# A change to a kernel

A Trainium2 kernel in raw Bass. Each change is traced through the code before it is run; then its result is given, and at the end why.

## The inputs

From the reference program:

~~~python
kernel_name = 'mk_macaron_d1_jaxref_r8_023bc1'
_drawn_inputs = setup_inputs
def setup_inputs(seed: int=0):
    np.random.seed(seed)
    _w = jnp.asarray
    def _L0_attn_setup():
        import jax, jax.numpy as jnp
        import numpy as np
        KEY_DIM = 16
        key = jax.random.key(seed)
        k1, k2, k3, k4, k5 = jax.random.split(key, 5)
        B, N, D, H, KD, VD = (2, 256, 128, 16, 16, 64)
        return {'x': jax.random.normal(k1, (B, N, D), dtype=jnp.float32), 'query_proj': jax.random.normal(k2, (H, KD, D), dtype=jnp.float32) * 0.02, 'key_proj': jax.random.normal(k3, (H, KD, D), dtype=jnp.float32) * 0.02, 'value_proj': jax.random.normal(k4, (H, VD, D), dtype=jnp.float32) * 0.02, 'output_proj': jax.random.normal(k5, (D, H, VD), dtype=jnp.float32) * 0.02}
    _L0_attn_in = _L0_attn_setup()
    def _L0_ffn_setup():
        import jax, jax.numpy as jnp
        import numpy as np
        NS, L, H = (8, 256, 128)
        M, E, K = (512, 8, 2)
        EPS = 1e-09
        key = jax.random.key(seed)
        ks = jax.random.split(key, 5)
        s = 0.02
        return {'x': jax.random.normal(ks[0], (NS, L, H), jnp.float32), 'Wr': jax.random.normal(ks[1], (H, E), jnp.float32) * s, 'br': jnp.zeros((E,), jnp.float32), 'W1': jax.random.normal(ks[2], (E, H, M), jnp.float32) * s, 'b1': jnp.zeros((E, M), jnp.float32), 'W2': jax.random.normal(ks[3], (E, M, H), jnp.float32) * s, 'b2': jnp.zeros((E, H), jnp.float32)}
    _L0_ffn_in = _L0_ffn_setup()
    _d = {'L0_attn_x': _L0_attn_in['x'], 'L0_attn_query_proj': _L0_attn_in['query_proj'], 'L0_attn_key_proj': _L0_attn_in['key_proj'], 'L0_attn_value_proj': _L0_attn_in['value_proj'], 'L0_attn_output_proj': _L0_attn_in['output_proj'], 'L0_ffn_Wr': _L0_ffn_in['Wr'], 'L0_ffn_br': _L0_ffn_in['br'], 'L0_ffn_W1': _L0_ffn_in['W1'], 'L0_ffn_b1': _L0_ffn_in['b1'], 'L0_ffn_W2': _L0_ffn_in['W2'], 'L0_ffn_b2': _L0_ffn_in['b2']}
    _x0 = _d['L0_attn_x']
    _d['L0_attn_x'] = jax.random.normal(jax.random.fold_in(jax.random.key(seed), 1), (2, 1024, 128), dtype=_x0.dtype)
    del _x0
    return _d
def setup_inputs(seed=0):
    import zlib
    import numpy as np
    out = dict(_drawn_inputs(seed))
    spreads = {'L0_ffn_br': (0.0, 0.1), 'L0_ffn_b1': (0.0, 0.469), 'L0_ffn_b2': (0.0, 0.1)}
    factors = {'L0_attn_query_proj': 8.0,
     'L0_attn_key_proj': 8.0,
     'L0_attn_value_proj': 8.0,
     'L0_attn_output_proj': 8.0}
    for name, (base, spread) in spreads.items():
        noise = np.random.default_rng([zlib.crc32(name.encode()), seed]).standard_normal(out[name].shape)
        drawn = base * np.exp(spread * noise) if base else spread * noise
        out[name] = jnp.asarray(drawn.astype(out[name].dtype))
    for name, factor in factors.items():
        out[name] = (out[name] * factor).astype(out[name].dtype)
    return out
~~~

## The kernel

This version passes the check below. Parts that the changes do not touch are left out, as marked.

~~~python
import concourse.bass as bass
from concourse import mybir
from contextlib import ExitStack
F32 = mybir.dt.float32
F32R = mybir.dt.float32r
ALU = mybir.AluOpType
ACT = mybir.ActivationFunctionType
AX = mybir.AxisListType
P = 128
D = 128
B, N = 2, 1024
TOK = B * N
NT = TOK // P
GR = TOK // 512
TPG = NT // GR
E, M = 8, 512
MC = M // P
H, KD, VD = 16, 16, 64
QUAD = 4
QUADS = H // QUAD
MT = N // P
LN_EPS = 1e-5
EPS = 1e-9
SCALE = float(KD) ** -0.5
PARTS = 4
C_ID, C_PRI = 0, P
C_W = P + E
def macaron_kernel(nc, x, cst, wqk, wv, wo, wr, br, w1, b1, w2, b2, out):
    ctx = ExitStack()
    with ctx:
        def sem(name):
            return ctx.enter_context(nc.semaphore(name))
        def sb(name, shape, dt, stack=ctx):
            return stack.enter_context(nc.sbuf_tensor(name, shape, dt))
        ps = ctx.enter_context(nc.psum_tensor("ps", [P, 8 * 512], F32))
        def bank(b, n=1):
            return ps[:, b * 512:(b + n) * 512]
# ... lines 38 to 79 left out
        RING = 4
        att = ExitStack()
        V = sb("V", [P, NT, H * VD], F32, att)
# ... lines 83 to 107 left out
        qkd = nc.dram_tensor("qk_parts", [2, H, 2, KD, TOK], F32, kind="Internal").ap()
        gd = [nc.dram_tensor(f"gates{f}", [P, P], F32, kind="Internal").ap() for f in range(2)]
# ... lines 110 to 130 left out
        def back_bank(n, g):
            return g % 2 if n.k == 2 else (4, 5, 0, 1)[g]
        def back_pe(pe, n, g):
            if n.k == 2 and g >= 2:
                pe.wait_ge(n.res, g - 1)
            for t in range(TPG):
                at = (g * TPG + t) * P
                last = nc.tensor.transpose(bank(back_bank(n, g))[:, t * P:(t + 1) * P], n.src[:, at:at + P], ident)
            last.then_inc(n.back, 1)
        def residual_dve(dve, n, g):
            dve.wait_ge(n.back, g + 1)
            xg = xt[:, g * TPG:(g + 1) * TPG, :]
            nc.vector.tensor_tensor(xg, xg, bank(back_bank(n, g)).rearrange("p (t d) -> p t d", d=D),
                                    ALU.add).then_inc(n.res, 1)
        def forward_pe(pe, n, g):
            pe.wait_ge(n.xn, g + 1)
            if g >= 2:
                pe.wait_ge(n.lo, g - 1)
            for t in range(TPG):
                last = nc.tensor.transpose(bank(6 + g % 2)[:, t * P:(t + 1) * P], xn[:, g % 2, t, :], ident)
            last.then_inc(n.fwd, 1)
        def norm_pe(pe, n, F):
            for g in range(GR + 1):
                if n.k == 2 and g < 2:
                    pe.wait_ge(s_sum, B * QUADS * OUTS + SUM0 - 1 + g)
                    back_pe(pe, n, g + 2)
                if g < GR:
                    forward_pe(pe, n, g)
                if g > 0:
                    logits_pe(pe, F, g - 1)
        def high_act(act, n, g):
            cols = slice(g * 512, (g + 1) * 512)
            act.wait_ge(n.fwd, g + 1)
            if n.k != 1:
                nc.scalar.activation(xf[:, cols], bank(6 + g % 2), ACT.Copy).then_inc(n.x32, 1)
            nc.scalar.activation(xhi[:, cols], bank(6 + g % 2), ACT.Copy).then_inc(n.hi, 1)
        def norm_act(act, n):
            for g in range(GR):
                high_act(act, n, g)
        def norm_pool(pool, n):
            for g in range(GR):
                r = rstd[:, g * TPG:(g + 1) * TPG]
                pool.wait_ge(n.mv, g + 1)
                nc.gpsimd.tensor_scalar(r, mv[:, g * TPG:(g + 1) * TPG, 1], LN_EPS, None, ALU.add).then_inc(n.eps, 1)
                pool.wait_ge(n.eps, g + 1)
                nc.gpsimd.tensor_tensor(r, r, mhalf[:, :], ALU.pow).then_inc(n.rstd, 1)
# ... lines 177 to 189 left out
        def scaled_dve(dve, n, g):
            dve.wait_ge(n.rstd, g + 1)
            if g >= 2:
                dve.wait_ge(n.fwd, g - 1)
            for t in range(TPG):
                a = g * TPG + t
                last = nc.vector.tensor_scalar(xn[:, g % 2, t, :], xt[:, a, :], mv[:, a, 0:1], rstd[:, a:a + 1],
                                               ALU.subtract, ALU.mult)
            last.then_inc(n.xn, 1)
        def low_dve(dve, n, g):
            cols = slice(g * 512, (g + 1) * 512)
            dve.wait_ge(n.hi, g + 1)
            nc.vector.tensor_tensor(xlo[:, cols], bank(6 + g % 2), xhi[:, cols].bitcast(F32),
                                    ALU.subtract).then_inc(n.lo, 1)
        def norm_dve(dve, n):
            done = 2 if n.k == 2 else 0
            for g in range(done, GR + 2):
                if g < GR:
                    statistics_dve(dve, n, g)
                if done <= g - 1 < GR:
                    scaled_dve(dve, n, g - 1)
                if g >= 2:
                    low_dve(dve, n, g - 2)
# ... lines 213 to 240 left out
        SKEW = 3
        def load_expert(q, F, e, u):
            q.dma_start(w1raw[:, u, :], w1[bass.ds(e, 1), :, :].rearrange("a p n -> (a p) n")).then_inc(F.w[u], 16)
            q.dma_start(w2raw[:, u, :], w2[bass.ds(e, 1), :, :].rearrange("a p n -> (a p) n")).then_inc(F.w[u], 16)
        def load_gates(q, F, e, u):
            src = gd[F.f].rearrange("a b -> (a b)").rearrange("(e n) -> e n", e=E)[bass.ds(e, 1), :]
            q.dma_start(gb[:, u, :], src.broadcast_to([P, TOK])).then_inc(F.gb[u], 16)
        def load_bias(q, F, e, u):
            q.dma_start(b1_sb[:, u, :], b1[bass.ds(e, 1), :, :].rearrange("a p n -> (a p) n")).then_inc(F.b1[u], 16)
        def first_weights_sync(sp, F):
            for e in range(2):
                load_expert(sp, F, e, e)
                load_bias(sp, F, e, e)
        def first_weights_act(act, F):
            act.wait_ge(F.w[0], 32)
            high_weights(F, 0)
        def first_weights_pool(pool, F):
            pool.wait_ge(F.whi, 1)
            low_weights(F, 0)
        def high_weights(F, u):
            nc.scalar.activation(w1hi[:, u, :], w1raw[:, u, :], ACT.Copy)
            nc.scalar.activation(w2hi[:, u, :], w2raw[:, u, :], ACT.Copy).then_inc(F.whi, 1)
        def low_weights(F, u):
            nc.gpsimd.tensor_tensor(w1lo[:, u, :], w1raw[:, u, :], w1hi[:, u, :].bitcast(F32), ALU.subtract)
            nc.gpsimd.tensor_tensor(w2lo[:, u, :], w2raw[:, u, :], w2hi[:, u, :].bitcast(F32),
                                    ALU.subtract).then_inc(F.wready, 1)
# ... lines 267 to 281 left out
        def ffn_units(eng, body):
            body(0, True, False)
            with eng.Fori(1, E // 2 - 1) as i:
                body(i, False, False)
            body(E // 2 - 1, False, True)
        def next_expert(i, s):
            return s % GR == 0 and not (isinstance(i, int) and i == E // 2 - 1 and s >= GR)
        def logits_pe(pe, F, g):
            pe.wait_ge(F.n.x32, g + 1)
            for t in range(g * TPG, (g + 1) * TPG):
                last = nc.tensor.matmul(bank(5)[:, t * E:(t + 1) * E], xf[:, t * P:(t + 1) * P], wr_sb[:, :],
                                        start=True, stop=True)
            last.then_inc(F.logit, 1)
        def ffn_pe(pe, F):
            pe.wait_ge(F.n.lo, GR)
            def hidden(i, s, mc):
                u, tt = (s // GR) % 2, s % GR
                if tt == 0 and mc == 0:
                    pe.wait_ge(F.wready, i * 2 + (s // GR + 1))
                if not (isinstance(i, int) and i == 0 and s == 0):
                    pe.wait_ge(F.gelu, i * 32 + (4 * s + mc - 3))
                w = slice(mc * P, (mc + 1) * P)
                cols = slice(tt * 512, (tt + 1) * 512)
                nc.tensor.matmul(bank(mc), w1lo[:, u, w], xhi[:, cols], start=True, stop=False)
                nc.tensor.matmul(bank(mc), w1hi[:, u, w], xlo[:, cols], start=False, stop=False)
                nc.tensor.matmul(bank(mc), w1hi[:, u, w], xhi[:, cols], start=False, stop=True).then_inc(F.h, 1)
            def output(i, s, mc):
                u, tt = s // GR, s % GR
                if mc == 0:
                    pe.wait_ge(F.scaled, i * 8 + (s + S0 - 3))
                pe.wait_ge(F.lo, i * 32 + (4 * s + mc + 1 + L0))
                w = slice(mc * D, (mc + 1) * D)
                y = bank(4 + s % 4)
                nc.tensor.matmul(y, w2lo[:, u, w], hhi[:, s % 2, mc, :], start=(mc == 0), stop=False)
                nc.tensor.matmul(y, w2hi[:, u, w], hlo[:, s % 2, mc, :], start=False, stop=False)
                last = nc.tensor.matmul(y, w2hi[:, u, w], hhi[:, s % 2, mc, :], start=False, stop=(mc == MC - 1))
                if mc == MC - 1:
                    last.then_inc(F.y, 1)
            for mc in range(MC):
                hidden(0, 0, mc)
            def body(i, first, last):
                for s in range(2 * GR):
                    if first and s == 2:
                        pe.wait_ge(F.g, 1)
                        nc.tensor.transpose(bank(7)[:, 0:P], gte[:, :, :].rearrange("p e t -> p (e t)"),
                                            ident).then_inc(F.gT, 1)
                    for mc in range(MC):
                        if not (last and s == 2 * GR - 1):
                            hidden(i, s + 1, mc)
                        if first and s == 3 and mc == 0:
                            pe.wait_ge(F.gTs, 1)
                        output(i, s, mc)
            ffn_units(pe, body)
            pe.wait_ge(F.gelu, GR * E * MC)
            for g in range(GR):
                pe.wait_ge(F.acc, A0 + GR * (E - 1) + g + 1)
                back_pe(pe, F.after, g)
        def ffn_act(act, F):
            act.wait_ge(F.sh, 1)
            nc.scalar.activation(pr[:, :, :], pr[:, :, :], ACT.Exp).then_inc(F.ex, 1)
            def front(i, s):
                u = s // GR % 2
                if s % GR == 0:
                    act.wait_ge(F.b1[u], i * 16 + (s // (2 * GR) + 1) * 16)
                for mc in range(MC):
                    act.wait_ge(F.h, i * 32 + (4 * s + mc + 1))
                    act.wait_ge(F.lo, i * 32 + (4 * s + mc + 1))
                    nc.scalar.activation(hf[:, mc, :], bank(mc), ACT.Gelu,
                                         bias=b1_sb[:, u, mc:mc + 1]).then_inc(F.gelu, 1)
            def back(i, s):
                if next_expert(i, s):
                    u = (s // GR + 1) % 2
                    e = i * 2 + s // GR
                    act.wait_ge(F.y, e * 4 + Y0)
                    act.wait_ge(F.w[u], (i + (s // GR + 1) // 2) * 32 + 32)
                    high_weights(F, u)
            def body(i, first, last):
                for s in range(2 * GR):
                    if not (last and s == 2 * GR - 1):
                        front(i, s + 1)
                    back(i, s)
            front(0, 0)
            ffn_units(act, body)
        def ffn_pool(pool, F):
            nc.gpsimd.memset(acc[:, :], 0.0).then_inc(F.acc0, 1)
            if F.f == 0:
                first_weights_pool(pool, F)
                att_weights_pool(pool)
            def body(i, first, last):
                for s in range(2 * GR):
                    tt = s % GR
                    pool.wait_ge(F.scaled, i * 8 + (s + 1 + S0))
                    a = acc[:, tt * 512:(tt + 1) * 512]
                    nc.gpsimd.tensor_tensor(a, a, ysc[:, s % 2, :], ALU.add).then_inc(F.acc, 1)
                    if tt == GR - 2 and not last:
                        pool.wait_ge(F.whi, i * 2 + (s // GR + 3))
                        low_weights(F, s // GR)
            pool.wait_ge(F.whi, 2)
            low_weights(F, 1)
            pool.wait_ge(F.acc0, 1)
            ffn_units(pool, body)
        def ffn_dve(dve, F):
            dve.wait_ge(F.logit, GR)
            nc.vector.tensor_tensor(pr[:, :, :], bank(5)[:, 0:NT * E].rearrange("p (t e) -> p t e", e=E),
                                    br_sb[:, :].unsqueeze(1).broadcast_to([P, NT, E]), ALU.add).then_inc(F.lg, 1)
            dve.wait_ge(F.lg, 1)
            nc.vector.tensor_reduce(col[:, :], pr[:, :, :], AX.X, ALU.max).then_inc(F.lg, 1)
            dve.wait_ge(F.lg, 2)
            nc.vector.tensor_tensor(pr[:, :, :], pr[:, :, :], col[:, :].unsqueeze(2).broadcast_to([P, NT, E]),
                                    ALU.subtract).then_inc(F.sh, 1)
            nc.vector.memset(mark[:, 0 + 4 * F.f:1 + 4 * F.f], 0.0).then_inc(F.scaled, S0)
            nc.vector.memset(mark[:, 1 + 4 * F.f:2 + 4 * F.f], 0.0).then_inc(F.acc, A0)
            nc.vector.memset(mark[:, 2 + 4 * F.f:3 + 4 * F.f], 0.0).then_inc(F.y, Y0)
            nc.vector.memset(mark[:, 3 + 4 * F.f:4 + 4 * F.f], 0.0).then_inc(F.lo, L0)
            def router():
                count = [0]
                def link(ins):
                    count[0] += 1
                    ins.then_inc(F.chain, 1)
                def linked():
                    dve.wait_ge(F.chain, count[0])
                def over(t):
                    return t.unsqueeze(2).broadcast_to([P, NT, E])
                dve.wait_ge(F.ex, 1)
                link(nc.vector.tensor_reduce(col[:, :], pr[:, :, :], AX.X, ALU.add))
                yield
                linked()
                link(nc.vector.reciprocal(rcol[:, :], col[:, :]))
                yield
                linked()
                link(nc.vector.tensor_tensor(pr[:, :, :], pr[:, :, :], over(rcol[:, :]), ALU.mult))
                for k in range(2):
                    src = (pr, rest)[k]
                    one = pick[:, k, :, :]
                    yield
                    linked()
                    link(nc.vector.tensor_reduce(col[:, :], src[:, :, :], AX.X, ALU.max))
                    yield
                    linked()
                    link(nc.vector.tensor_tensor(one, src[:, :, :], over(col[:, :]), ALU.is_equal))
                    yield
                    linked()
                    link(nc.vector.tensor_tensor(gw[:, :, :], one, priority.unsqueeze(1).broadcast_to([P, NT, E]),
                                                 ALU.mult))
                    yield
                    linked()
                    link(nc.vector.tensor_reduce(col[:, :], gw[:, :, :], AX.X, ALU.max))
                    yield
                    linked()
                    link(nc.vector.tensor_tensor(one, gw[:, :, :], over(col[:, :]), ALU.is_equal))
                    if k == 0:
                        yield
                        linked()
                        link(nc.vector.scalar_tensor_tensor(rest[:, :, :], one, -2.0, pr[:, :, :], ALU.mult, ALU.add))
                yield
                linked()
                link(nc.vector.tensor_tensor(gw[:, :, :], pick[:, 0, :, :], pick[:, 1, :, :], ALU.add))
                yield
                linked()
                link(nc.vector.tensor_tensor(gw[:, :, :], gw[:, :, :], pr[:, :, :], ALU.mult))
                for last in range(2):
                    yield
                    linked()
                    link(nc.vector.tensor_reduce(col[:, :], gw[:, :, :], AX.X, ALU.add))
                    yield
                    linked()
                    link(nc.vector.tensor_scalar(col[:, :], col[:, :], EPS, None, ALU.add))
                    yield
                    linked()
                    link(nc.vector.reciprocal(rcol[:, :], col[:, :]))
                    yield
                    linked()
                    if not last:
                        link(nc.vector.tensor_tensor(gw[:, :, :], gw[:, :, :], over(rcol[:, :]), ALU.mult))
                nc.vector.scalar_tensor_tensor(gte[:, :, :].rearrange("p e t -> p t e"), gw[:, :, :], 0.5,
                                               over(rcol[:, :]), ALU.mult, ALU.mult).then_inc(F.g, 1)
            def front(i, s, gates=iter(())):
                dve.wait_ge(F.y, i * 8 + (s + Y0 - 1))
                for mc in range(MC):
                    dve.wait_ge(F.gelu, i * 32 + (4 * s + mc + 1))
                    nc.vector.tensor_copy(hhi[:, s % 2, mc, :], hf[:, mc, :]).then_inc(F.hi, 1)
                    next(gates, None)
                    dve.wait_ge(F.hi, i * 32 + (4 * s + mc + 1))
                    nc.vector.tensor_tensor(hlo[:, s % 2, mc, :], hf[:, mc, :], hhi[:, s % 2, mc, :].bitcast(F32),
                                            ALU.subtract).then_inc(F.lo, 1)
                    next(gates, None)
            def back(i, s):
                u, tt = s // GR, s % GR
                if tt == 0:
                    dve.wait_ge(F.gb[u], i * 16 + 16)
                dve.wait_ge(F.y, i * 8 + (s + 1 + Y0))
                dve.wait_ge(F.acc, i * 8 + (s + A0 - 1))
                nc.vector.scalar_tensor_tensor(ysc[:, s % 2, :], bank(4 + s % 4), b2_sb[:, bass.ds(i * 2 + u, 1)],
                                               gb[:, u, tt * 512:(tt + 1) * 512], ALU.add,
                                               ALU.mult).then_inc(F.scaled, 1)
            def body(i, first, last):
                for s in range(2 * GR):
                    if not (last and s + SKEW >= 2 * GR):
                        front(i, s + SKEW)
                    back(i, s)
            gates = router()
            for _ in range(3):
                next(gates)
            for s in range(SKEW):
                front(0, s, gates)
            for _ in gates:
                pass
            dve.wait_ge(F.gT, 1)
            nc.vector.tensor_copy(gT[:, :], bank(7)[:, 0:P]).then_inc(F.gTs, 1)
            ffn_units(dve, body)
        s_wv = sem("s_wv")
        s_wqk = sem("s_wqk")
        s_whi = sem("s_whi")
        s_wlo = sem("s_wlo")
        s_qk = sem("s_qk")
        s_qkhi = sem("s_qkhi")
        s_qklo = sem("s_qklo")
        s_st = [sem(f"s_st{u}") for u in range(4)]
        s_v = sem("s_v")
        s_va = sem("s_va")
        s_vq = [sem(f"s_vq{u}") for u in range(2)]
        s_k0 = sem("s_k0")
        s_a0 = sem("s_a0")
        s_pair = [sem(f"s_pair{u}") for u in range(2)]
        s_wo = [sem(f"s_wo{u}") for u in range(2)]
        s_s = sem("s_s")
        s_max = sem("s_max")
        s_exp = sem("s_exp")
        s_hi = sem("s_hi")
        s_lo = sem("s_lo")
        s_rs = sem("s_rs")
        s_vsh = sem("s_vsh")
        s_vsl = sem("s_vsl")
        s_vsn = sem("s_vsn")
        s_av = sem("s_av")
        s_avh = sem("s_avh")
        s_o = sem("s_o")
        s_op = sem("s_op")
        s_sum = sem("s_sum")
        EXP0, LO0, AV0, O0, OP0, SUM0 = 3, RING, 8, 2, 4, 3
        STEPS = 4 * MT
        PST = 2 * MT
        CYCLE = 4
        WHOLE = [1]
        SPLIT = [r for r in range(CYCLE) if r not in WHOLE]
        def step(i, b, s):
            return i * STEPS + (b * QUADS * STEPS + s)
        def kind(s):
            return WHOLE if s % CYCLE in WHOLE else SPLIT
        def is_whole(s):
            return kind(s) is WHOLE
        def nth(i, b, s):
            n, per_quad = len(kind(s)), STEPS // CYCLE * len(kind(s))
            return i * per_quad + (b * QUADS * per_quad + s // CYCLE * n + kind(s).index(s % CYCLE))
        def slot_of(s):
            return nth(0, 0, s) % (2 if is_whole(s) else RING)
        def wait_slot(eng, i, b, s):
            used = s - 1
            while kind(used) is not kind(s) or slot_of(used) != slot_of(s):
                used -= 1
            eng.wait_ge(s_av, step(i, b, used + (AV0 + 1)))
        LEAD = 6
        OUTS = STEPS // MT
        def ring_slot(s):
            r = s % STEPS
            return (r + sum(x < r for x in range(LEAD % MT, STEPS, MT))) % 3
        OUT_SLOT = (LEAD % MT + 1) % 3
        def out_bank(i, b, s):
            very_last = isinstance(i, int) and b == B - 1 and s == STEPS + MT - 1
            return 2 * (ring_slot(STEPS - 1) if very_last else OUT_SLOT)
        def out_number(i, b, s):
            return i * OUTS + (b * QUADS * OUTS + (s + 1) // MT - 2)
        ROTATED = range(MT, STEPS + MT)
        def quads(eng, b, body):
            with eng.Fori(0, QUADS - 1) as i:
                body(i, b)
            body(QUADS - 1, b)
        def placed(i, b, s):
            if s >= STEPS and isinstance(i, int) and i == QUADS - 1:
                i, b, s = 0, b + 1, s - STEPS
            return (i, b, s) if b < B else None
        def head(i, b, h):
            return i * 4 + (b * H + h)
        UNITS = [(what, hg, g) for g in range(GR) for what in range(2) for hg in range(2)]
        def att_sync(sp):
            def load_pair(b, j, u):
                cols = slice(b * N, (b + 1) * N)
                for hh in range(2):
                    for part in range(2):
                        rows = slice(hh * 64 + 2 * part * KD, hh * 64 + 2 * (part + 1) * KD)
                        src = qkd[0, bass.ds(j * 2 + hh, 1), part, :, cols].broadcast_to([2, KD, N])
                        sp.dma_start(qs[rows, u, :].bitcast(F32), src).then_inc(s_pair[u], 16)
                    rows = slice(hh * 64, hh * 64 + PARTS * KD)
                    src = qkd[1, bass.ds(j * 2 + hh, 1), :, :, cols].rearrange("a c k n -> (a c k) n")
                    src = src.unsqueeze(0).broadcast_to([2, 2 * KD, N])
                    sp.dma_start(ks[rows, u, hh, :].bitcast(F32), src).then_inc(s_pair[u], 16)
            def load_wo(j, u):
                for part in range(2):
                    sp.dma_start(wo_sb[part * VD:(part + 1) * VD, 2 * u:2 * u + 2, :],
                                 wo[bass.ds(j * 2, 2), :, :].rearrange("a v d -> v a d")).then_inc(s_wo[u], 16)
            def load_values(b, j, u):
                src = V[:, b * MT:(b + 1) * MT, bass.ds(j * (2 * VD), 2 * VD)]
                sp.dma_start(vq[:, u, :, :], src).then_inc(s_vq[u], 16)
            def stage(n):
                what, hg, g = UNITS[n]
                sp.wait_ge(s_qklo, n + 1)
                rows = slice(hg * 8, hg * 8 + 8)
                for part, st in enumerate((sthi, stlo)):
                    dst = qkd[what, rows, part, :, g * 512:(g + 1) * 512]
                    sp.dma_start(dst, st[:, n % 4, :].bitcast(F32)).then_inc(s_st[n % 4], 16)
            early_units = len(UNITS) * 3 // 4
            for n in range(early_units):
                stage(n)
            for u in range(4):
                sp.wait_ge(s_st[u], 32 * len(UNITS) // B // 4)
            sp.wait_ge(s_k0, 1)
            load_pair(0, 0, 0)
            for n in range(early_units, len(UNITS)):
                stage(n)
            load_pair(0, 1, 1)
            sp.wait_ge(s_va, NT)
            for p in range(2):
                load_values(0, p, p)
            for p in range(2):
                load_wo(p, p)
            for u in range(4):
                sp.wait_ge(s_st[u], 32 * len(UNITS) // 4)
            def body(i, b):
                wrapped = isinstance(i, int)
                if wrapped and b == B - 1:
                    return
                for u in range(2):
                    sp.wait_ge(s_s, step(i, b, (u + 1) * PST))
                    if wrapped:
                        load_pair(b + 1, u, u)
                    else:
                        load_pair(b, i * 2 + (u + 2), u)
                    sp.wait_ge(s_av, step(i, b, (u + 1) * PST + AV0))
                    if wrapped:
                        load_values(b + 1, u, u)
                    else:
                        load_values(b, i * 2 + (u + 2), u)
                for u in range(2):
                    sp.wait_ge(s_op, out_number(i, b, (2 * u + 3) * MT - 1) + (1 + OP0))
                    load_wo(u if wrapped else i * 2 + (u + 2), u)
            for b in range(B):
                quads(sp, b, body)
        def att_pe(pe):
            n = norms[1]
            for g in range(2):
                forward_pe(pe, n, g)
            pe.wait_ge(s_wlo, 2)
            def values(unit):
                t, half = divmod(unit, 2)
                if unit >= 2:
                    pe.wait_ge(s_va, unit - 1)
                w = slice(half * 512, (half + 1) * 512)
                cols = slice(t * P, (t + 1) * P)
                o = bank(4 + unit % 2)
                nc.tensor.matmul(o, xlo[:, cols], wvhi[:, w], start=True, stop=False)
                nc.tensor.matmul(o, xhi[:, cols], wvlo[:, w], start=False, stop=False)
                nc.tensor.matmul(o, xhi[:, cols], wvhi[:, w], start=False, stop=True).then_inc(s_v, 1)
            for u, (what, hg, g) in enumerate(UNITS):
                if what == 0 and hg == 0:
                    pe.wait_ge(n.lo, g + 1)
                if u >= 2:
                    pe.wait_ge(s_qklo, u - 1)
                cols = slice(g * 512, (g + 1) * 512)
                w = slice((what * 2 + hg) * P, (what * 2 + hg + 1) * P)
                o = bank(2 + u % 2)
                nc.tensor.matmul(o, wqklo[:, w], xhi[:, cols], start=True, stop=False)
                nc.tensor.matmul(o, wqkhi[:, w], xlo[:, cols], start=False, stop=False)
                nc.tensor.matmul(o, wqkhi[:, w], xhi[:, cols], start=False, stop=True).then_inc(s_qk, 1)
                values(u)
                if u % 4 == 1 and g < 2:
                    forward_pe(pe, n, g + 2)
            for unit in range(len(UNITS), 2 * NT):
                values(unit)
            pe.wait_ge(s_va, 2 * NT)
            pe.wait_ge(s_qklo, len(UNITS))
            def scores(i, b, s):
                if placed(i, b, s) is None:
                    return
                i, b, s = placed(i, b, s)
                p, r = divmod(s, PST)
                hh, m = divmod(r, MT)
                if r == 0:
                    pe.wait_ge(s_pair[p % 2], i * 96 + ((b * QUADS + p // 2) * 96 + 96))
                behind = (s - LEAD) % MT
                if behind == 3:
                    pe.wait_ge(s_sum, out_number(i, b, s - LEAD - 4) + (1 + SUM0))
                else:
                    back = 2 if behind in (1, 2) else 3
                    pe.wait_ge(s_exp, step(i, b, s + (EXP0 + 1 - back)))
                slot = ring_slot(s)
                for half in range(2):
                    last = nc.tensor.matmul(bank(2 * slot + half), ks[:, p % 2, hh, m * P:(m + 1) * P],
                                            qs[:, p % 2, half * 512:(half + 1) * 512], start=True, stop=True)
                last.then_inc(s_s, 1)
            def products(i, b, s):
                if placed(i, b, s) is None:
                    return
                i, b, s = placed(i, b, s)
                r = s % MT
                if is_whole(s):
                    pe.wait_ge(s_exp, step(i, b, s + (1 + EXP0)))
                    pe.wait_ge(s_vsn, nth(i, b, s) + 1)
                else:
                    pe.wait_ge(s_lo, nth(i, b, s) + (1 + LO0))
                    pe.wait_ge(s_vsl, nth(i, b, s) + 1)
                for half in range(2):
                    cols = slice(half * 512, (half + 1) * 512)
                    if r == 0:
                        pe.wait_ge(s_o, head(i, b, s // MT) * 2 + (half + 1))
                    if is_whole(s):
                        n = slot_of(s)
                        last = nc.tensor.matmul(bank(6 + half)[0:VD, :], vsn[:, n, :], efn[:, n, cols],
                                                start=False, stop=False)
                    else:
                        n = slot_of(s)
                        nc.tensor.matmul(bank(6 + half), vs[:, n, :], elo[:, n, cols], start=(r == 0), stop=False)
                        last = nc.tensor.matmul(bank(6 + half), vs[:, n, :], ehi[:, n, cols],
                                                start=False, stop=(r == MT - 1))
                    if half == 0 and r == MT - 1:
                        last.then_inc(s_avh, 1)
                last.then_inc(s_av, 1)
            def outproj(i, b, s):
                p, half = divmod((s + 1) // MT - 2, 2)
                n = out_number(i, b, s)
                used = s + LEAD - 1
                while placed(i, b, used) is None or 2 * ring_slot(used) != out_bank(i, b, s):
                    used -= 1
                pe.wait_ge(s_exp, step(i, b, used + (1 + EXP0)))
                pe.wait_ge(s_o, head(i, b, 2 * p + 1) * 2 + (half + 1 + O0))
                pe.wait_ge(s_wo[p], i * 32 + (b * QUADS + 1) * 32)
                for hh in range(2):
                    last = nc.tensor.matmul(bank(out_bank(i, b, s)), wo_sb[:, 2 * p + hh, :],
                                            oT[:, 2 * p + hh, half * 512:(half + 1) * 512],
                                            start=(hh == 0), stop=(hh == 1))
                last.then_inc(s_op, 1)
            def pe_step(i, b, s, out):
                if s % MT != 0:
                    scores(i, b, s + LEAD)
                products(i, b, s)
                if s % MT == MT - 1:
                    scores(i, b, s + LEAD + 1)
                if s % MT == 0 and out:
                    outproj(i, b, s - 1)
            for s in range(LEAD + 1):
                scores(0, 0, s)
            for s in range(MT + 1):
                pe_step(0, 0, s, False)
            def body(i, b):
                last = isinstance(i, int) and b == B - 1
                for s in ROTATED:
                    if last and s + 1 == STEPS - 2:
                        pe.wait_ge(s_exp, step(i, b, STEPS - 1 + EXP0))
                        for g in range(2):
                            back_pe(pe, norms[2], g)
                    pe_step(i, b, s + 1, True)
            for b in range(B):
                quads(pe, b, body)
        def att_weights_sync(sp):
            sp.dma_start(wqkraw[:, :], wqk).then_inc(s_wqk, 16)
            sp.dma_start(wvraw[:, :], wv).then_inc(s_wv, 16)
        def att_weights_act(act):
            act.wait_ge(s_wqk, 16)
            nc.scalar.activation(wqkhi[:, :], wqkraw[:, :], ACT.Copy).then_inc(s_whi, 1)
            act.wait_ge(s_wv, 16)
            nc.scalar.activation(wvhi[:, :], wvraw[:, :], ACT.Copy).then_inc(s_whi, 1)
        def att_weights_pool(pool):
            pool.wait_ge(s_whi, 1)
            nc.gpsimd.tensor_tensor(wqklo[:, :], wqkraw[:, :], wqkhi[:, :].bitcast(F32), ALU.subtract).then_inc(s_wlo, 1)
            pool.wait_ge(s_whi, 2)
            nc.gpsimd.tensor_tensor(wvlo[:, :], wvraw[:, :], wvhi[:, :].bitcast(F32), ALU.subtract).then_inc(s_wlo, 1)
        def att_act(act):
            for g in range(2):
                high_act(act, norms[1], g)
            def values(unit):
                t, half = divmod(unit, 2)
                act.wait_ge(s_v, unit + 1)
                nc.scalar.activation(V[:, t, half * 512:(half + 1) * 512], bank(4 + unit % 2),
                                     ACT.Copy).then_inc(s_va, 1)
            for n, (what, hg, g) in enumerate(UNITS):
                act.wait_ge(s_qk, n + 1)
                if n >= 4:
                    act.wait_ge(s_st[n % 4], 32 * (n // 4))
                nc.scalar.activation(sthi[:, n % 4, :], bank(2 + n % 2), ACT.Copy,
                                     scale=(SCALE, 1.0)[what]).then_inc(s_qkhi, 1)
                values(n)
                if n % 4 == 1 and g < 2:
                    high_act(act, norms[1], g + 2)
            for unit in range(len(UNITS), 2 * NT):
                values(unit)
            nc.scalar.activation(mark[:, 12:13], ident[:, 0:1], ACT.Copy).then_inc(s_exp, EXP0)
            def exps(i, b, s):
                at = placed(i, b, s)
                if at:
                    i1, b1, s1 = at
                    c = s1 % 8
                    act.wait_ge(s_max, step(i1, b1, s1 + 1))
                    if is_whole(s1):
                        wait_slot(act, i1, b1, s1)
                        e = efn[:, slot_of(s1), :]
                    else:
                        act.wait_ge(s_lo, nth(i1, b1, s1) + 1)
                        e = ef[:, slot_of(s1), :]
                    nc.scalar.activation(e, bank(2 * ring_slot(s1), 2), ACT.Exp, bias=nmax[:, c:c + 1],
                                         accum_out=esum[:, c:c + 1]).then_inc(s_exp, 1)
                if s > 0 and not is_whole(s - 1):
                    i1, b1, s1 = placed(i, b, s - 1)
                    act.wait_ge(s_exp, step(i1, b1, s1 + (1 + EXP0)))
                    wait_slot(act, i1, b1, s1)
                    n = slot_of(s1)
                    nc.scalar.activation(ehi[:, n, :], ef[:, n, :], ACT.Copy).then_inc(s_hi, 1)
            exps(0, 0, 0)
            for u in range(4):
                act.wait_ge(s_st[u], 32 * len(UNITS) // 4)
            def body(i, b):
                for s in range(STEPS):
                    exps(i, b, s + 1)
            for b in range(B):
                quads(act, b, body)
        def att_dve(dve):
            n = norms[1]
            statistics_dve(dve, n, 0)
            statistics_dve(dve, n, 1)
            scaled_dve(dve, n, 0)
            statistics_dve(dve, n, 2)
            scaled_dve(dve, n, 1)
            low_dve(dve, n, 0)
            statistics_dve(dve, n, 3)
            low_dve(dve, n, 1)
            scaled_dve(dve, n, 2)
            for u, (what, hg, g) in enumerate(UNITS):
                dve.wait_ge(s_qkhi, u + 1)
                nc.vector.scalar_tensor_tensor(stlo[:, u % 4, :], bank(2 + u % 2), (SCALE, 1.0)[what],
                                               sthi[:, u % 4, :].bitcast(F32), ALU.mult,
                                               ALU.subtract).then_inc(s_qklo, 1)
                if u == 1:
                    scaled_dve(dve, n, 3)
                if u % 4 == 2 and g < 2:
                    low_dve(dve, n, g + 2)
            nc.vector.memset(mark[:, 8:9], 0.0).then_inc(s_av, AV0)
            nc.vector.memset(mark[:, 9:10], 0.0).then_inc(s_lo, LO0)
            nc.vector.memset(mark[:, 10:11], 0.0).then_inc(s_op, OP0)
            nc.vector.memset(mark[:, 11:12], 0.0).then_inc(s_o, O0)
            nc.vector.memset(mark[:, 13:14], 0.0).then_inc(s_sum, SUM0)
            def front(i, b, s):
                at = placed(i, b, s)
                if at:
                    i1, b1, s1 = at
                    dve.wait_ge(s_s, step(i1, b1, s1 + 1))
                    nc.vector.tensor_reduce(nmax[:, s1 % 8:s1 % 8 + 1], bank(2 * ring_slot(s1), 2), AX.X, ALU.max,
                                            negate=True).then_inc(s_max, 1)
                def values(i, b, s):
                    h = s // MT
                    return vq[:, h // 2 % 2, s % MT, h % 2 * VD:(h % 2 + 1) * VD]
                one = placed(i, b, s - 1) if s >= 1 else None
                two = placed(i, b, s - 2) if s >= 2 else None
                if one:
                    i1, b1, s1 = one
                    c = s1 % 8
                    dve.wait_ge(s_exp, step(i1, b1, s1 + (1 + EXP0)))
                    nc.vector.reciprocal(rsum[:, c:c + 1], esum[:, c:c + 1]).then_inc(s_rs, 1)
                if two and not is_whole(two[2]):
                    i2, b2, s2 = two
                    c, n = s2 % 8, slot_of(s2)
                    dve.wait_ge(s_vsh, nth(i2, b2, s2) + 1)
                    nc.vector.scalar_tensor_tensor(vs[:, n, VD:2 * VD], values(i2, b2, s2), rsum[:, c:c + 1],
                                                   vs[:, n, 0:VD].bitcast(F32), ALU.mult,
                                                   ALU.subtract).then_inc(s_vsl, 1)
                if one:
                    c = s1 % 8
                    wait_slot(dve, i1, b1, s1)
                    dve.wait_ge(s_rs, step(i1, b1, s1 + 1))
                    if s1 % PST == 0:
                        p1 = s1 // PST
                        dve.wait_ge(s_vq[p1 % 2], i1 * 16 + (b1 * QUADS + p1 // 2 + 1) * 16)
                    if is_whole(s1):
                        dst, done = vsn[:, slot_of(s1), :], s_vsn
                    else:
                        dst, done = vs[:, slot_of(s1), 0:VD], s_vsh
                    nc.vector.tensor_scalar(dst, values(i1, b1, s1), rsum[:, c:c + 1], None,
                                            ALU.mult).then_inc(done, 1)
            AHEAD = 5
            def dve_step(i, b, s, out):
                if s % MT > 2:
                    front(i, b, s + AHEAD)
                if s % MT == MT - 1:
                    at = placed(i, b, s)
                    if at:
                        i1, b1, s1 = at
                        h = s1 // MT
                        dve.wait_ge(s_op, out_number(i1, b1, (h // 2 * 2 + 3 - QUAD) * MT - 1) + (1 + OP0))
                        for half in range(2):
                            if half == 0:
                                dve.wait_ge(s_avh, head(i1, b1, h + 1))
                            else:
                                dve.wait_ge(s_av, step(i1, b1, s1 + (1 + AV0)))
                            nc.vector.tensor_copy(oT[:, h % QUAD, half * 512:(half + 1) * 512],
                                                  bank(6 + half)).then_inc(s_o, 1)
                    for k in range(3):
                        front(i, b, s + AHEAD + 1 + k)
                    if out:
                        n, half = out_number(i, b, s), (s + 1) // MT % 2
                        dve.wait_ge(s_op, n + (1 + OP0))
                        dve.wait_ge(s_sum, n + SUM0)
                        a = aT[:, b * N + half * 512:b * N + (half + 1) * 512]
                        nc.vector.tensor_tensor(a, a, bank(out_bank(i, b, s)), ALU.add).then_inc(s_sum, 1)
            for s in range(AHEAD + 3):
                front(0, 0, s)
            for s in range(MT):
                dve_step(0, 0, s, False)
            def body(i, b):
                last = isinstance(i, int) and b == B - 1
                for s in ROTATED:
                    if last and s == STEPS - 1:
                        for g in range(2):
                            statistics_dve(dve, norms[2], g)
                    if last and s == STEPS + MT - 1:
                        for g in range(2):
                            scaled_dve(dve, norms[2], g)
                    dve_step(i, b, s, True)
            dve.wait_ge(s_a0, 1)
            for b in range(B):
                quads(dve, b, body)
        def att_pool(pool):
            nc.gpsimd.memset(aT[:, :], 0.0).then_inc(s_a0, 1)
            for u in range(4):
                pool.wait_ge(s_st[u], 32 * len(UNITS) // 4)
            def body(i, b):
                for s in range(STEPS):
                    if not is_whole(s):
                        n = slot_of(s)
                        pool.wait_ge(s_hi, nth(i, b, s) + 1)
                        wait_slot(pool, i, b, s)
                        nc.gpsimd.tensor_tensor(elo[:, n, :], ef[:, n, :], ehi[:, n, :].bitcast(F32),
                                                ALU.subtract).then_inc(s_lo, 1)
            for b in range(B):
                quads(pool, b, body)
        block = ctx.enter_context(nc.Block())
        @block.sync
        def _(sp):
            sp.dma_start(xt[:, 0:TPG, :], x_v[0]).then_inc(s_x[0], 16)
            sp.dma_start(consts[:, :], cst).then_inc(s_cst, 16)
            for g in range(1, GR):
                sp.dma_start(xt[:, g * TPG:(g + 1) * TPG, :], x_v[g]).then_inc(s_x[g], 16)
            sp.dma_start(wr_sb[:, :], wr).then_inc(s_cst, 16)
            sp.dma_start(br_sb[:, :], br.unsqueeze(0).broadcast_to([P, E])).then_inc(s_cst, 16)
            sp.dma_start(b2_sb[:, :], b2).then_inc(s_cst, 16)
            first_weights_sync(sp, ffns[0])
            att_weights_sync(sp)
            ffn_sync(sp, ffns[0])
            att_sync(sp)
            for u in range(2):
                sp.wait_ge(s_vq[u], 16 * QUADS * B)
            first_weights_sync(sp, ffns[1])
            sp.wait_ge(s_sum, B * QUADS * OUTS + SUM0)
            for u in range(4):
                sp.wait_ge(s_st[u], 32 * len(UNITS) // 4)
            ffn_sync(sp, ffns[1])
            for g in range(GR):
                sp.wait_ge(norms[3].res, g + 1)
                sp.dma_start(out_v[g], xt[:, g * TPG:(g + 1) * TPG, :]).then_inc(s_out, 16)
            sp.wait_ge(s_out, 16 * GR)
            for F in ffns:
                sp.wait_ge(F.gd, 16)
        @block.gpsimd
        def _(pool):
            nc.gpsimd.memset(mhalf[:, :], -0.5).then_inc(s_fill, 1)
            pool.wait_ge(s_fill, 1)
            nc.gpsimd.memset(ks[:, :, :, :].bitcast(F32), 0.0).then_inc(s_k0, 1)
            norm_pool(pool, norms[0])
            ffn_pool(pool, ffns[0])
            norm_pool(pool, norms[1])
            att_pool(pool)
            first_weights_pool(pool, ffns[1])
            norm_pool(pool, norms[2])
            ffn_pool(pool, ffns[1])
        @block.scalar
        def _(act):
            act.wait_ge(s_cst, 64)
            first_weights_act(act, ffns[0])
            norm_act(act, norms[0])
            att_weights_act(act)
            ffn_act(act, ffns[0])
            att_act(act)
            first_weights_act(act, ffns[1])
            norm_act(act, norms[2])
            ffn_act(act, ffns[1])
        @block.vector
        def _(dve):
            dve.wait_ge(s_cst, 64)
            norm_dve(dve, norms[0])
            ffn_dve(dve, ffns[0])
            att_dve(dve)
            norm_dve(dve, norms[2])
            ffn_dve(dve, ffns[1])
            for g in range(GR):
                residual_dve(dve, norms[3], g)
        @block.tensor
        def _(pe):
            pe.wait_ge(s_cst, 64)
            norm_pe(pe, norms[0], ffns[0])
            ffn_pe(pe, ffns[0])
            att_pe(pe)
            norm_pe(pe, norms[2], ffns[1])
            ffn_pe(pe, ffns[1])
def kernel(L0_attn_x, L0_attn_query_proj, L0_attn_key_proj, L0_attn_value_proj, L0_attn_output_proj,
           L0_ffn_Wr, L0_ffn_br, L0_ffn_W1, L0_ffn_b1, L0_ffn_W2, L0_ffn_b2):
    import numpy as np
    import concourse.bacc as bacc
    from concourse.bass_utils import run_bass_kernel_spmd
    query = np.asarray(L0_attn_query_proj).reshape(KD, H, D).transpose(1, 0, 2)
    key = np.asarray(L0_attn_key_proj)
    consts = np.zeros((P, C_W), np.float32)
    consts[:, C_ID:C_ID + P] = np.eye(P)
    consts[:, C_PRI:] = E - np.arange(E)
    arrays = {
        "x": L0_attn_x,
        "cst": consts,
        "wqk": np.concatenate([query.reshape(H * KD, D), key.reshape(H * KD, D)]).T,
        "wv": np.asarray(L0_attn_value_proj).reshape(H * VD, D).T,
        "wo": np.asarray(L0_attn_output_proj).transpose(1, 2, 0),
        "wr": L0_ffn_Wr,
        "br": L0_ffn_br,
        "w1": L0_ffn_W1,
        "b1": np.asarray(L0_ffn_b1).reshape(E, MC, P).transpose(0, 2, 1),
        "w2": np.asarray(L0_ffn_W2).reshape(E, MC, P, D).transpose(0, 2, 1, 3).reshape(E, P, MC * D),
        "b2": np.asarray(L0_ffn_b2).T,
    }
    nc = bacc.Bacc("TRN2", target_bir_lowering=False, num_devices=1)
    feed, args = {}, []
    for name, a in arrays.items():
        a = np.ascontiguousarray(a)
        feed[f"in_{name}"] = a
        args.append(nc.dram_tensor(f"in_{name}", a.shape, F32, kind="ExternalInput").ap())
    args.append(nc.dram_tensor("out_0", (B, N, D), F32, kind="ExternalOutput").ap())
    macaron_kernel(nc, *args)
    return run_bass_kernel_spmd(nc, [feed], core_ids=[0]).results[0]["out_0"]
~~~

## The check

Each version is built for the chip and then run in the instruction-level simulator with its race detector on. The run must end, and the outputs must be finite and agree with the reference within bounds. A version can fail by a data race, a semaphore race, a deadlock, NaN or inf, wrong values, a read of memory that it has not written, or a refusal by the build. The simulator fills memory that was never written with NaN and refuses most reads of bytes that still belong to an earlier tile.

## Change 1, to the kernel above

~~~diff
--- before.py
+++ after.py
@@ -540,7 +540,7 @@
             while kind(used) is not kind(s) or slot_of(used) != slot_of(s):
                 used -= 1
             eng.wait_ge(s_av, step(i, b, used + (AV0 + 1)))
-        LEAD = 6
+        LEAD = 5
         OUTS = STEPS // MT
         def ring_slot(s):
             r = s % STEPS
@@ -864,7 +864,7 @@
                         dst, done = vs[:, slot_of(s1), 0:VD], s_vsh
                     nc.vector.tensor_scalar(dst, values(i1, b1, s1), rsum[:, c:c + 1], None,
                                             ALU.mult).then_inc(done, 1)
-            AHEAD = 5
+            AHEAD = 4
             def dve_step(i, b, s, out):
                 if s % MT > 2:
                     front(i, b, s + AHEAD)
~~~

### Trace

1. Hunk 1 sets `LEAD = 5`. It touches `ring_slot` (the three two-bank score slots, banks 0 to 5), `OUT_SLOT`, `out_bank`, the waits in `scores`, `used` in `outproj`, and PE issue order. Hunk 2 sets `AHEAD = 4`. It moves every DVE `front` one step nearer to the evacuation and the output add.

2. The ring. `range(5, 32, 8)` is 5, 13, 21, 29, so the slots are 0..5: 0,1,2,0,1,2; 6:1; 7:2; 8:0; 13:2; 14:1; 27:0; 28:1; 29:2; 30:1; 31:2. `OUT_SLOT = (5 % 8 + 1) % 3 = 0`, and the skipped slot after 5, 13, 21 and 29 is 0, which agrees. A quad advances 32+4 = 36, so s=32 is slot 0 again. Under the old LEAD the skipped slot was 1, so outputs went to bank 2; now they go to bank 0.

3. Do the waits in `scores` still name the previous user? s=13 (behind 0, back 3) waits for exp(10), slot 2. s=14 (back 2) waits for exp(12), slot 1. s=15 waits for exp(13), slot 2. s=24 (behind 3) waits `s_sum` for `out_number(15)` = 0, the output in slot 0. Where no output has run, s=16, scores(15) has already waited for exp(13), which covers exp(11) of slot 0. The ordinary waits hold.

4. `outproj` at s=15: `used` starts at 19, ring slot (19+2)%3 = 0, so it waits for exp(19), the last slot-0 reader. scores(20) and scores(21), issued earlier, use slots 1 and 2.

5. Can the DVE order deadlock? At s=15: front(19), evacuation of head 1, then fronts 20, 21, 22 and the add. products(15) needs vsl(15), made in front(17). outproj needs max(19), made before the evacuation. scores(22) needs exp(20), whose max is in front(20). The values for s=20 wait for av(15), already seen by the evacuation. No cycle appears. The prologue runs fronts 0..6, then `dve_step(3)` runs front(7): contiguous.

6. The fixed-bank user is the last quad of b=1. Before `pe_step(30)` PE runs `pe.wait_ge(s_exp, step(i, b, STEPS - 1 + EXP0))`, i.e. exp(30) done, then `back_pe(pe, norms[2], g)` for g 0 and 1. For k == 2 `back_bank` is `g % 2`: banks 0 and 1, all of slot 0. For g < 2 `back_pe` has no wait of its own.

7. Who last used slot 0 there? scores(27) did, and exp(30) follows exp(27) on ACT. After that, at `pe_step(24)`, `outproj(23)` writes bank 0, sitting between scores(29) and scores(30). Its reader is the DVE add `nc.vector.tensor_tensor(a, a, bank(out_bank(i, b, s)), ALU.add).then_inc(s_sum, 1)` in `dve_step(23)`.

8. Does exp(30) imply that this add has finished? `dve_step(23)` issues front(27), the evacuation, fronts 28, 29, 30, and only then the add. exp(30) needs `s_max` from the start of front(30), ahead of the add. Nothing in exp(30)'s other conditions (`s_lo` of an older split step) depends on `s_sum`.

9. Does anything else on PE imply it? The `s_sum` wait that would protect this bank belongs to s=32, yet `placed` gives None for it in the last quad, so it is never issued. scores(30) waits exp(28) and scores(31) waits exp(29). products(28) needs vsl(28) and products(29) needs vsn(29), both inside front(30), still before the add. products(24) waits for `s_o` from the evacuation of head 2, earlier again. front(31), the first later DVE event, feeds products(30), which PE issues after `back_pe`. So no chain orders the add before the transposes into bank 0.

10. The old code kept these apart: outputs sat in bank 2, and slot 0's last user was score step 30, exactly what the exp(30) wait covers. Now a VectorE read and TensorE writes on bank 0 are unordered; the Trainium skill's PSUM page says the chip neither arbitrates nor stalls in such a case.

11. A further place: `outproj(31)` also writes bank 0 after `back_pe`. It waits for `s_o` of head 3's first half, issued on DVE after `statistics_dve(dve, norms[2], g)`. Whether that function reads the transposes is left out, so nothing rests on it. `very_last` gives bank 4, slot of s=31, and waits exp(31).

12. The count-based waits and queue order show no hang. The first fault forecast is the unordered pair on PSUM bank 0: the DVE add for `outproj(23)` of the last quad against `back_pe(norms[2], 0)`. The missing order holds on every schedule, even where timing would let the add finish early. A data race is expected.

Verdict before the run: it fails with a data race (chance of passing: 6 in 100).

### Result

The version failed with a data race.

~~~text
PsumBankConflict: PSUM bank conflict (core 0): PE WRITE(ps) and the earlier DVE READ(ps) both use PSUM bank 0, partitions 0-31, and nothing orders them: the earlier instruction is DVE instruction #1494 and engine PE is only synchronized with DVE instructions through #1493.
Prior Instruction I-5620 : DVE TensorTensor wait:S[s_sum]>=32 out=[dt.float32@aT_set+1536:[[2048, 128], [1, 512]]] in=[dt.float32@aT_set+1536:[[2048, 128], [1, 512]], dt.float32@ps_set:[[4096, 128], [1, 512]]] op=AluOpType.add  update:S[s_sum]++1
Current Instruction I-9176 :  PE Matmult wait:S[s_exp]>=258 out=[dt.float32@ps_set:[[4096, 128], [1, 128]]] in=[dt.float32@consts_set:[[136, 128], [1, 128]], dt.float32@aT_set:[[2048, 128], [1, 128]]] start_tensor_calc=True stop_tensor_calc=True is_transpose=True tile_size=(128, 128) tile_position=(0, 0) 
~~~

## Trying a fix

Steps 7 to 9 found this fault. I-5620, waiting for `s_sum` 32, is output 29's add in `dve_step(23)`; I-9176, waiting for `s_exp` 258, is the first transpose of `back_pe(pe, norms[2], 0)`. Both use bank 0; PE needs `s_sum` at 33.

~~~diff
--- before.py
+++ after.py
@@ -737,4 +737,5 @@
                     if last and s + 1 == STEPS - 2:
                         pe.wait_ge(s_exp, step(i, b, STEPS - 1 + EXP0))
+                        pe.wait_ge(s_sum, out_number(i, b, 3 * MT - 1) + (1 + SUM0))
                         for g in range(2):
                             back_pe(pe, norms[2], g)
~~~

`out_number(3, 1, 23)` is 29, so the wait asks for 33, which the named add supplies. That add needs `outproj(23)`, issued in `pe_step(24)`, and front(30), whose scores come in `pe_step(25)`; both precede the wait, so no cycle appears. The next increment follows `outproj(31)`, behind the wait. The remaining risk is `outproj(31)` reusing bank 0: its `s_o` wait follows `statistics_dve` in DVE order, which likely holds the bank's reader. Chance of passing: 88 in 100.

The patched version passed the check.

The pass confirms that one wait orders the add before the transposes, and that the wait brings no deadlock; the patched version was not run on a chip. It cures the fault and keeps both `LEAD = 5` and `AHEAD = 4`. It gives up any overlap of `back_pe` with that add. The forecast's "likely" about `statistics_dve` rests on left-out lines; the run reported no conflict on bank 0 there. No other place needs mending.

## Why change 1 failed

The rule, from the message and the Trainium skill's PSUM page, is that two engines on one bank and quadrant must be ordered. With `LEAD = 6` outputs went to bank 2, so exp(30) covered the last read of slot 0. On a chip an overlap raises `PSUM_COLLISION` and can corrupt the read. The accesses left unordered are this one add's read and the transposes' writes, so harm is possible though not certain (not run).

The trace in hindsight. The forecast was right. Steps 7 to 9 decided it and hold. Step 9's claim that PE's latest DVE knowledge ends inside front(30) is confirmed by #1493 against #1494.

Step 11's doubt rests on `statistics_dve`, whose lines are left out. The patched version still writes `outproj(31)` to bank 0 and passed, so no unordered access was found there. Step 5's finding of no deadlock now has a run that ends behind it, though with one wait more on PE.

To carry over. When a lookahead constant also fixes which PSUM slot rotates out, recompute the slot at the end of the last loop trip and check that code with a hard-coded bank there is still ordered after that slot's true last user, by its own wait or by a chain of others, and not only after the last user in the old layout.
